# A change to a kernel

A Trainium2 kernel in Tile. Each change is traced through the code before it is run; then its result is given, and at the end why.

## The inputs

From the reference program:

~~~python
kernel_name = 'mk_gnn_resnorm_d2_gnn_r16_d9120f'
def setup_inputs(seed: int=0):
    np.random.seed(seed)
    _w = jnp.asarray
    def _rec_inputs():
        import jax
        import jax.numpy as jnp
        _gk = jax.random.key(seed)
        x = -0.0003713 + 1 * jax.random.normal(jax.random.fold_in(_gk, 1), (6250, 256), jnp.float32)
        src = jax.random.randint(jax.random.fold_in(_gk, 2), (100000,), 0, 6250, jnp.int32)
        dst = jnp.minimum((6250 * jax.random.uniform(jax.random.fold_in(_gk, 3), (100000,)) ** 2.0).astype(jnp.int32), 99999)
        _o = jnp.argsort(dst, stable=True)
        src = src[_o]
        dst = dst[_o]
        edge_type_8 = jax.random.randint(jax.random.fold_in(_gk, 12), (100000,), 0, 8, jnp.int32)
        return (x, src, dst, edge_type_8)
    x, src, dst, edge_type_8 = _rec_inputs()
    def _L0_gnn_setup():
        import jax, jax.numpy as jnp
        import numpy as np
        N, E, D, R, L = (3125, 15625, 256, 8, 3)
        key = jax.random.key(seed)
        k = jax.random.split(key, 7)
        scale = 1.0 / np.sqrt(D)
        x = jax.random.normal(k[0], (N, D), dtype=jnp.float32)
        edge_index = jax.random.randint(k[1], (2, E), 0, N, dtype=jnp.int64)
        edge_type = jax.random.randint(k[2], (E,), 0, R, dtype=jnp.int64)
        W_rel = jax.random.normal(k[3], (L, R, D, D), dtype=jnp.float32) * scale
        W_root = jax.random.normal(k[4], (L, D, D), dtype=jnp.float32) * scale
        bias = jax.random.normal(k[5], (L, D), dtype=jnp.float32) * 0.02
        return {'x': x, 'edge_index': edge_index, 'edge_type': edge_type, 'W_rel': W_rel, 'W_root': W_root, 'bias': bias}
    _L0_gnn_all = _L0_gnn_setup()
    _L0_gnn_in = {k: v for k, v in _L0_gnn_all.items() if k in ('W_rel', 'W_root', 'bias')}
    del _L0_gnn_all
    def _L1_gnn_setup():
        import jax, jax.numpy as jnp
        import numpy as np
        N, IN_CH, HEADS, OUT_CH, E = (3125, 256, 4, 64, 50000)
        key = jax.random.key(seed)
        k1, k2, k3, k4, k5 = jax.random.split(key, 5)
        x = jax.random.normal(k1, (N, IN_CH), dtype=jnp.float32)
        edge_index = jax.random.randint(k2, (2, E), 0, N, dtype=jnp.int64)
        bw = float(np.sqrt(6.0 / (IN_CH + HEADS * OUT_CH)))
        ba = float(np.sqrt(6.0 / (HEADS + OUT_CH)))
        weight = jax.random.uniform(k3, (IN_CH, HEADS * OUT_CH), jnp.float32, -bw, bw)
        attn_l = jax.random.uniform(k4, (HEADS, OUT_CH), jnp.float32, -ba, ba)
        attn_r = jax.random.uniform(k5, (HEADS, OUT_CH), jnp.float32, -ba, ba)
        return {'x': x, 'edge_index': edge_index, 'weight': weight, 'attn_l': attn_l, 'attn_r': attn_r}
    _L1_gnn_all = _L1_gnn_setup()
    _L1_gnn_in = {k: v for k, v in _L1_gnn_all.items() if k in ('weight', 'attn_l', 'attn_r')}
    del _L1_gnn_all
    return {'x': x, 'src': src, 'dst': dst, 'edge_type_8': edge_type_8, 'L0_gnn_W_rel': _L0_gnn_in['W_rel'], 'L0_gnn_W_root': _L0_gnn_in['W_root'], 'L0_gnn_bias': _L0_gnn_in['bias'], 'L1_gnn_weight': _L1_gnn_in['weight'], 'L1_gnn_attn_l': _L1_gnn_in['attn_l'], 'L1_gnn_attn_r': _L1_gnn_in['attn_r']}
~~~

## The kernel

This version passes the check below.

~~~python
import math
from contextlib import ExitStack
import concourse.bass as bass
import concourse.tile as tile
from concourse import bass_isa, mybir
from concourse.bass import ds
from concourse.masks import make_identity
from concourse._compat import with_exitstack
F32 = mybir.dt.float32
I32 = mybir.dt.int32
AF = mybir.ActivationFunctionType
ALU = mybir.AluOpType
AX = mybir.AxisListType
PSUM = bass.MemoryType.PSUM
DRAM = bass.MemoryType.DRAM
DVE = mybir.EngineType.DVE
P = 128
EPS = 1e-5
GT = 4
NS = (4, 3)
PAD = 32
MARGIN = 800
AHEAD = 4
LEAD = 6
GWIN = 256
GK = 8
GCW = 512
class Plan:
    def __init__(self, N, E, R):
        self.N, self.E = N, E
        self.NT = (N + P - 1) // P
        self.T = (E + P - 1) // P
        self.CH = (self.T + P - 1) // P
        self.W = []
        for c in range(self.CH):
            f = min(1.0, (c + 1) * P * P / E)
            step = 2.0 * N * f / E
            self.W.append(min(PAD, math.ceil(P * step + 5 * math.sqrt(P) * step + 2)))
        self.WMAX = max(self.W)
        self.TM = min(range(self.T // 2 - 16, self.T // 2 + 16),
                      key=lambda t: (len(self.shared(t)), abs(t - self.T / 2)))
    def reach(self, tiles):
        return {j for t in tiles for j in range(self.touched(t)[0], self.touched(t)[1] + 1)}
    def shared(self, tm):
        return self.reach(range(tm)) & self.reach(range(tm, self.T))
    def order(self):
        g = [list(range(k, min(k + GT, self.T))) for k in range(0, self.T, GT)][::-1]
        a = [[t for t in k if t >= self.TM] for k in g if k[-1] >= self.TM]
        b = [[t for t in k if t < self.TM] for k in g if k[0] < self.TM]
        n = max(1, len(b) - LEAD)
        seq, k = [], 0
        for i, g in enumerate(b):
            while k < len(a) and k * n <= i * len(a):
                seq.append((0, a[k]))
                k += 1
            seq.append((1, g))
        return seq + [(0, g) for g in a[k:]]
    def high(self, t):
        return max(self.N * ((P * (t + 1) + MARGIN) / self.E) ** 2, 127.0)
    def low(self, t):
        return self.N * (max(0.0, P * t - MARGIN) / self.E) ** 2 - 1.0
    def touched(self, t):
        hi = self.high(t)
        return (max(0, math.floor((self.low(t) - 1) / P)),
                0 if hi == 127.0 else min(self.NT - 1, math.floor((hi + 1) / P)))
@with_exitstack
def kernel_body(
    ctx: ExitStack,
    tc: tile.TileContext,
    x: bass.AP,
    src: bass.AP,
    dst: bass.AP,
    edge_type: bass.AP,
    w_rel: bass.AP,
    w_root: bass.AP,
    bias: bass.AP,
    weight: bass.AP,
    attn_l: bass.AP,
    attn_r: bass.AP,
    out: bass.AP,
):
    nc = tc.nc
    N, D = x.shape
    E = src.shape[0]
    L, R = w_rel.shape[0], w_rel.shape[1]
    H, DH = attn_l.shape
    KC = D // P
    pl = Plan(N, E, R)
    NT, T, CH, WMAX = pl.NT, pl.T, pl.CH, pl.WMAX
    LAST = N - (NT - 1) * P
    assert R * WMAX * KC <= 512 and E >= NT * P and NT <= P
    const = ctx.enter_context(tc.tile_pool(name="const", bufs=1))
    dram = ctx.enter_context(tc.tile_pool(name="dram", bufs=1, space=DRAM))
    xs = [x] + [dram.tile([N, D], F32, name=f"x{l}") for l in range(1, L)]
    flag = const.tile([1, 1], I32, name="flag")
    fast(tc, const, pl, x, xs, src, dst, edge_type, w_rel, w_root, bias, weight,
         attn_l, attn_r, out, flag)
    bad = nc.values_load(flag[0:1, 0:1], min_val=0, max_val=4 * T)
    with tc.If(bad > 0):
        general(tc, x, src, dst, edge_type, w_rel, w_root, bias, weight, attn_l, attn_r, out)
def fast(tc, const, pl, x, xs, src, dst, edge_type, w_rel, w_root, bias, weight,
         attn_l, attn_r, out, flag):
    nc = tc.nc
    N, D = x.shape
    E = src.shape[0]
    L, R = w_rel.shape[0], w_rel.shape[1]
    H, DH = attn_l.shape
    KC = D // P
    NT, T, CH, WMAX = pl.NT, pl.T, pl.CH, pl.WMAX
    KR = KC * R
    with ExitStack() as top:
        tab = top.enter_context(tc.tile_pool(name="tab", bufs=1))
        ident = tab.tile([P, P], F32, name="ident")
        idx = tab.tile([P, CH * P], I32, name="idx")
        key = tab.tile([P, CH * P], F32, name="key")
        pos = tab.tile([1, CH * P], I32, name="pos")
        iota_p = tab.tile([P, 1], F32, name="iota_p")
        eps = tab.tile([P, 1], F32, name="eps")
        bias_b = tab.tile([P, L, D], F32, name="bias_b")
        w1x = tab.tile([P, KC, D + 2 * H], F32, name="w1x")
        altab = tab.tile([P, NT, H], F32, name="altab")
        psi = top.enter_context(tc.tile_pool(name="psi", bufs=1, space=PSUM))
        iota = psi.tile([P, R * WMAX], F32, name="iota")
        dram = top.enter_context(tc.tile_pool(name="lanes", bufs=1, space=DRAM))
        lane = dram.tile([NT * P], I32, name="lane")
        with tc.tile_pool(name="ps_p", bufs=2, space=PSUM) as ps_p:
            tables(tc, pl, ps_p, src, dst, edge_type, ident, idx, key, pos, iota, iota_p,
                   lane, flag, R, H)
        y = dram.tile([NT * P, D], F32, name="y")
        with ExitStack() as s:
            wp = s.enter_context(tc.tile_pool(name="wp", bufs=2))
            sp = s.enter_context(tc.tile_pool(name="sp", bufs=1))
            mp = s.enter_context(tc.tile_pool(name="mp", bufs=8))
            op = s.enter_context(tc.tile_pool(name="op", bufs=AHEAD + 2))
            xp = s.enter_context(tc.tile_pool(name="xp", bufs=3))
            ps_w = s.enter_context(tc.tile_pool(name="ps_w", bufs=5, space=PSUM))
            ps_d = s.enter_context(tc.tile_pool(name="ps_d", bufs=1, space=PSUM))
            ps_t = s.enter_context(tc.tile_pool(name="ps_t", bufs=1, space=PSUM))
            S = [sp.tile([P, KR, n * P + PAD], F32, name=f"S{f}") for f, n in enumerate(NS)]
            hold = {j: sp.tile([P, KR, P], F32, name=f"hold{j}") for j in sorted(pl.shared(pl.TM))}
            nc.vector.memset(eps, EPS)
            for t in S:
                nc.scalar.memzero(t)
            nc.sync.dma_start(bias_b, bias.rearrange("l d -> (l d)").partition_broadcast(P))
            fold_weights(tc, xp, w1x, weight, attn_l, attn_r)
            def load_w(l):
                wr = wp.tile([P, KC, R, D], F32, name="wr")
                wo = wp.tile([P, KC, D], F32, name="wo")
                for k in range(KC):
                    nc.scalar.dma_start(
                        wr[:, k], w_rel[l, :, k * P:(k + 1) * P, :].rearrange("r p e -> p r e"))
                    nc.scalar.dma_start(wo[:, k], w_root[l, k * P:(k + 1) * P, :])
                return wr, wo
            groups = pl.order()
            ready = {}
            for i, (f, g) in enumerate(groups):
                for j in pl.reach(g):
                    ready[f, j] = i
            with tc.manual_schedule():
                nxt = load_w(0)
                for l in range(L):
                    wr, wo = nxt
                    if l + 1 < L:
                        nxt = load_w(l + 1)
                    layer(tc, pl, l, l == L - 1, groups, ready, S, hold, idx, key, pos, iota, ident,
                          wr, wo, bias_b, x, xs, eps, w1x, altab, y,
                          mp, op, xp, ps_w, ps_d, ps_t, H)
        attention(tc, pl, lane, dst, idx, iota_p, ident, eps, w1x, altab, y, out, H)
def tables(tc, pl, ps_t, src, dst, edge_type, ident, idx, key, pos, iota, iota_p, lane, flag,
           R, H):
    nc = tc.nc
    E, NT, T, CH, WMAX = pl.E, pl.NT, pl.T, pl.CH, pl.WMAX
    TF = E // P
    with tc.tile_pool(name="prep", bufs=1) as prep:
        make_identity(nc, ident)
        row = prep.tile([P, R * WMAX], F32, name="row")
        nc.gpsimd.iota(row, pattern=[[1, R * WMAX]], base=0, channel_multiplier=0,
                       allow_small_or_imprecise_dtypes=True)
        nc.gpsimd.iota(iota_p, pattern=[[0, 1]], base=0, channel_multiplier=1,
                       allow_small_or_imprecise_dtypes=True)
        tn = prep.tile([P, CH], F32, name="tn")
        nc.gpsimd.iota(tn, pattern=[[P, CH]], base=0, channel_multiplier=1,
                       allow_small_or_imprecise_dtypes=True)
        nc.scalar.copy(iota, row)
        raw, flt = [], []
        for i, (a, eng) in enumerate(((src, nc.sync), (dst, nc.scalar), (edge_type, nc.sync))):
            r = prep.tile([P, CH, P], I32, name=f"raw{i}")
            nc.vector.memset(r[:, CH - 1], 0)
            n = TF - (CH - 1) * P
            if n:
                eng.dma_start(r[:n, CH - 1],
                              a[(CH - 1) * P * P:TF * P].rearrange("(p k) -> p k", k=P))
            if TF < T:
                eng.dma_start(r[n:n + 1, CH - 1], a[E - P:E].unsqueeze(0))
            if CH > 1:
                for c0, c1 in ((CH - 2, CH - 1), (0, CH - 2)):
                    if c1 > c0:
                        eng.dma_start(r[:, c0:c1], a[c0 * P * P:c1 * P * P].rearrange(
                            "(c p k) -> p c k", p=P, k=P))
            raw.append(r)
            flt.append(prep.tile([P, CH, P], F32, name=f"flt{i}"))
        sf, df, tf = flt
        parts = [(max(0, CH - 2), CH)]
        while parts[-1][0]:
            parts.append((max(0, parts[-1][0] - 4), parts[-1][0]))
        def turned(o, f, c0, c1):
            pt = ps_t.tile([P, 4 * P], F32, name="pt")
            for c in range(c0, c1):
                nc.tensor.transpose(pt[:, (c - c0) * P:(c - c0 + 1) * P], f[:, c], ident)
            nc.vector.tensor_copy(o[:, c0 * P:c1 * P], pt[:, :(c1 - c0) * P])
        for c0, c1 in parts:
            nc.vector.tensor_copy(sf[:, c0:c1], raw[0][:, c0:c1])
            turned(idx, sf, c0, c1)
        wm = prep.tile([P, CH], F32, name="wm")
        for c in range(CH):
            nc.vector.memset(wm[:, c:c + 1], float(pl.W[c] - 1))
        lim = float(pl.N) / float(E) ** 2
        most = prep.tile([P, CH], F32, name="most")
        nc.vector.tensor_scalar(most, tn, float(P), float(P + MARGIN), op0=ALU.mult, op1=ALU.add)
        nc.vector.tensor_tensor(most, most, most, ALU.mult)
        nc.vector.tensor_scalar(most, most, lim, float(P - 1), op0=ALU.mult, op1=ALU.max)
        nc.vector.tensor_tensor(most, most, wm, ALU.subtract)
        least = prep.tile([P, CH], F32, name="least")
        nc.vector.tensor_scalar(least, tn, float(P), float(-MARGIN), op0=ALU.mult, op1=ALU.add)
        nc.vector.tensor_scalar(least, least, 0.0, None, op0=ALU.max)
        nc.vector.tensor_tensor(least, least, least, ALU.mult)
        nc.vector.tensor_scalar(least, least, lim, -1.0, op0=ALU.mult, op1=ALU.add)
        nc.vector.tensor_scalar(least, least, 0.0, None, op0=ALU.max)
        lo = prep.tile([P, CH], F32, name="lo")
        hi = prep.tile([P, CH], F32, name="hi")
        posf = prep.tile([P, CH], F32, name="posf")
        qt = prep.tile([P, CH], F32, name="qt")
        at = prep.tile([P, CH], F32, name="at")
        def remainder(o, c0, c1, n):
            nc.vector.tensor_copy(o, at[:, c0:c1])
            for k in range(1, (NT - 1) // n + 1):
                nc.vector.tensor_scalar(qt[:, c0:c1], at[:, c0:c1], float(k * n * P),
                                        float(-n * P), op0=ALU.is_ge, op1=ALU.mult)
                nc.vector.tensor_tensor(o, o, qt[:, c0:c1], ALU.add)
        def place(o, c0, c1):
            m0, m1 = pl.TM // P, (pl.TM + P - 1) // P
            if min(c1, m1) > c0:
                remainder(o[:, c0:min(c1, m1)], c0, min(c1, m1), NS[1])
            if c1 > max(c0, m1):
                remainder(o[:, max(c0, m1):c1], max(c0, m1), c1, NS[0])
            if m0 < m1 and c0 <= m0 < c1:
                up = prep.tile([P, 1], F32, name="up")
                m = prep.tile([P, 1], F32, name="m")
                remainder(up, m0, m1, NS[0])
                nc.vector.tensor_scalar(m, tn[:, m0:m1], float(pl.TM) - 0.5, None, op0=ALU.is_gt)
                nc.vector.tensor_tensor(up, up, o[:, m0:m1], ALU.subtract)
                nc.vector.scalar_tensor_tensor(o[:, m0:m1], up, m, o[:, m0:m1],
                                               op0=ALU.mult, op1=ALU.add)
        for c0, c1 in parts:
            nc.vector.tensor_copy(df[:, c0:c1], raw[1][:, c0:c1])
            nc.scalar.copy(tf[:, c0:c1], raw[2][:, c0:c1])
            nc.vector.tensor_reduce(lo[:, c0:c1], df[:, c0:c1], AX.X, ALU.min)
            nc.vector.tensor_tensor(
                sf[:, c0:c1], df[:, c0:c1],
                lo[:, c0:c1].unsqueeze(2).to_broadcast([P, c1 - c0, P]), ALU.subtract)
            for c in range(c0, c1):
                nc.vector.scalar_tensor_tensor(sf[:, c], tf[:, c], float(pl.W[c]), sf[:, c],
                                               op0=ALU.mult, op1=ALU.add)
            turned(key, sf, c0, c1)
            nc.vector.tensor_tensor(at[:, c0:c1], lo[:, c0:c1], least[:, c0:c1], ALU.max)
            nc.vector.tensor_tensor(at[:, c0:c1], at[:, c0:c1], most[:, c0:c1], ALU.min)
            place(posf, c0, c1)
            pr = ps_t.tile([P, 4 * P], F32, name="pt")
            for c in range(c0, c1):
                nc.tensor.matmul(pr[0:1, (c - c0) * P:(c - c0 + 1) * P], posf[:, c:c + 1], ident,
                                 start=True, stop=True)
            nc.vector.tensor_copy(pos[0:1, c0 * P:c1 * P], pr[0:1, :(c1 - c0) * P])
        if TF < T:
            nc.vector.memset(key[:P - (E - TF * P), T - 1:T], -1.0)
        lane_i = prep.tile([P, P], I32, name="lane_i")
        nc.vector.tensor_scalar(lane_i, raw[0][:, 0], P - 1, None, op0=ALU.bitwise_and)
        nc.sync.dma_start(lane.rearrange("(t k) -> t k", k=P), lane_i[:NT])
        nc.vector.tensor_reduce(hi, df, AX.X, ALU.max)
        a = prep.tile([P, CH], F32, name="a")
        b = prep.tile([P, CH], F32, name="b")
        bad = prep.tile([P, CH], F32, name="bad")
        nc.vector.tensor_tensor(a, hi, lo, ALU.subtract)
        nc.vector.tensor_tensor(bad, a, wm, ALU.is_gt)
        nc.vector.tensor_tensor(a, lo, most, ALU.is_gt)
        nc.vector.tensor_tensor(bad, bad, a, ALU.add)
        nc.vector.tensor_tensor(a, least, lo, ALU.is_gt)
        nc.vector.tensor_tensor(bad, bad, a, ALU.add)
        nc.vector.tensor_scalar(a, hi, float(P) - 0.5, None, op0=ALU.is_gt)
        nc.vector.tensor_scalar(b, tn, float(NT) - 0.5, None, op0=ALU.is_lt)
        nc.vector.tensor_tensor(a, a, b, ALU.mult)
        nc.vector.tensor_tensor(bad, bad, a, ALU.add)
        nc.vector.tensor_scalar(b, tn, float(T) - 0.5, None, op0=ALU.is_lt)
        nc.vector.tensor_tensor(bad, bad, b, ALU.mult)
        tot = prep.tile([P, 1], F32, name="tot")
        one = prep.tile([P, P], F32, name="one")
        nc.vector.memset(one, 1.0)
        nc.vector.tensor_reduce(tot, bad, AX.X, ALU.add)
        pf = ps_t.tile([P, 4 * P], F32, name="pt")
        nc.tensor.matmul(pf[:, 0:1], one, tot, start=True, stop=True)
        nc.vector.tensor_copy(flag, pf[0:1, 0:1])
def fold_weights(tc, xp, w1x, weight, attn_l, attn_r):
    nc = tc.nc
    D = weight.shape[0]
    H, DH = attn_l.shape
    KC = D // P
    nc.sync.dma_start(w1x[:, :, :D], weight.rearrange("(k p) e -> p k e", p=P))
    with tc.tile_pool(name="fold", bufs=1) as fp:
        for i, a in enumerate((attn_r, attn_l)):
            ab = fp.tile([P, D], F32, name="ab")
            pr = fp.tile([P, KC, D], F32, name="pr")
            nc.sync.dma_start(ab, a.rearrange("h d -> (h d)").partition_broadcast(P))
            nc.vector.tensor_tensor(pr, w1x[:, :, :D], ab.unsqueeze(1).to_broadcast([P, KC, D]),
                                    ALU.mult)
            for k in range(KC):
                nc.vector.tensor_reduce(w1x[:, k, D + i * H:D + (i + 1) * H],
                                        pr[:, k].rearrange("p (h d) -> p h d", h=H), AX.X, ALU.add)
def layer(tc, pl, l, final, groups, ready, S, hold, idx, key, pos, iota, ident, wr, wo, bias_b, x, xs,
          eps, w1x, altab, y, mp, op, xp, ps_w, ps_d, ps_t, H):
    nc = tc.nc
    N, D = x.shape
    KC = D // P
    R = wr.shape[2]
    NT = pl.NT
    LAST = N - (NT - 1) * P
    NG = len(groups)
    table = xs[l]
    done = ([], [])
    late = {j for f, j in ready if f == 0}
    def rows(j):
        return P if j < NT - 1 else LAST
    def onehot(i):
        g = groups[i][1]
        w = R * pl.W[g[0] // P]
        oh = op.tile([P, GT, R * pl.WMAX], F32, name="oh")
        nc.vector.tensor_tensor(
            oh[:, :len(g), :w], iota[:, :w].unsqueeze(1).to_broadcast([P, len(g), w]),
            key[:, g[0]:g[-1] + 1].unsqueeze(2).to_broadcast([P, len(g), w]), ALU.is_equal)
        return oh
    def places(i):
        f, g = groups[i]
        _, v = nc.values_load_multi_w_load_instructions(
            pos[0:1, g[0]:g[-1] + 1], engines=[DVE], min_val=0, max_val=NS[f] * P - 1,
            skip_runtime_bounds_check_because="a remainder of the ring's size")
        return v
    def gather(i):
        g = groups[i][1]
        msg = mp.tile([P, GT, D], F32, name="msg")
        for q, t in enumerate(g):
            nc.gpsimd.indirect_dma_start(
                out=msg[:, q, :], out_offset=None, in_=table,
                in_offset=bass.IndirectOffsetOnAxis(ap=idx[:, t:t + 1], axis=0))
        return msg
    def windows(i, msg, oh):
        g = groups[i][1]
        w = R * pl.W[g[0] // P]
        nb = 512 // (KC * w)
        nb = 4 if nb >= 4 else 2 if nb >= 2 else 1
        res = []
        for n, (q, t) in enumerate(reversed(list(enumerate(g)))):
            if n % nb == 0:
                pb = ps_w.tile([P, 512], F32, name="pw")
            pw = pb[:, (n % nb) * KC * w:(n % nb + 1) * KC * w]
            for k in range(KC):
                nc.tensor.matmul(pw[:, k * w:(k + 1) * w], msg[:, q, k * P:(k + 1) * P],
                                 oh[:, q, :w], start=True, stop=True)
            res.append((q, t, pw))
        return res
    def add(i, wins, vals):
        f, g = groups[i]
        n = NS[f]
        W = pl.W[g[0] // P]
        for q, t, pw in wins:
            a, b = pl.touched(t)
            o = S[f][:, :, ds(vals[q], W)]
            ins = nc.vector.tensor_tensor(
                o, o, pw.rearrange("p (a b) -> p a b", b=W), ALU.add)
            for j in done[f][-n:]:
                assert j > b
                if all((j - m) % n for m in range(a, b + 1)):
                    tc.declare_no_dep(ins.ins, group=f"used{l}_{f}_{j}",
                                      reason="the window lies in other node tiles of the ring")
            for h, j in ready:
                assert (h != f or j <= b or j in done[f]
                        or j % n not in [m % n for m in range(a, b + 1)])
    def load_rows(j):
        n = rows(j)
        t = xp.tile([P, D], F32, name="xin", bufs=4)
        if n < P:
            nc.vector.memset(t, 0.0)
        nc.sync.dma_start(t[:n], table[j * P:j * P + n, :])
        return t
    def turn(t):
        pt = ps_t.tile([P, 4 * P], F32, name="pt")
        for k in range(KC):
            nc.tensor.transpose(pt[:, k * P:(k + 1) * P], t[:, k * P:(k + 1) * P], ident)
        xT = xp.tile([P, KC, P], F32, name="xT", bufs=4)
        nc.scalar.copy(xT.rearrange("p k n -> p (k n)"), pt[:, :D])
        return xT
    def fold(f, j):
        n = NS[f]
        if j % n == 0 and j:
            nc.vector.tensor_tensor(S[f][:, :, :PAD], S[f][:, :, :PAD], S[f][:, :, n * P:],
                                    ALU.add)
            nc.vector.memset(S[f][:, :, n * P:], 0.0)
    def cols(f, j):
        at = (j % NS[f]) * P
        return S[f][:, :, at:at + P]
    def keep(j):
        i = nc.scalar.copy(hold[j], cols(1, j))
        tc.add_to_no_dep_group(f"used{l}_1_{j}", i.ins)
        done[1].append(j)
        clear(1, j)
    def dense(f, j, xT):
        pd = ps_d.tile([P, 512], F32, name="pd")
        s = cols(f, j)
        for k in range(KC):
            nc.tensor.matmul(pd[:, :D], xT[:, k], wo[:, k], start=(k == 0), stop=False)
        for k in range(KC):
            for r in range(R):
                i = nc.tensor.matmul(pd[:, :D], s[:, k * R + r], wr[:, k, r],
                                     start=False, stop=(k == KC - 1 and r == R - 1))
                tc.add_to_no_dep_group(f"used{l}_{f}_{j}", i.ins)
        done[f].append(j)
        return pd
    def clear(f, j):
        i = nc.scalar.memzero(cols(f, j))
        tc.add_to_no_dep_group(f"used{l}_{f}_{j}", i.ins)
    def finish(j, pd):
        n = rows(j)
        nc.vector.tensor_tensor(pd[:, :D], pd[:, :D], bias_b[:, l], ALU.add)
        if not final:
            h = xp.tile([P, D], F32, name="h")
            nc.scalar.activation(h, pd[:, :D], AF.Relu)
            nc.sync.dma_start(xs[l + 1][j * P:j * P + n, :], h[:n])
            return
        xin = xp.tile([P, D], F32, name="xres")
        if n < P:
            nc.vector.memset(xin, 0.0)
        nc.sync.dma_start(xin[:n], x[j * P:j * P + n, :])
        z = xp.tile([P, D], F32, name="z")
        nc.vector.scalar_tensor_tensor(z, pd[:, :D], 0.0, xin, op0=ALU.max, op1=ALU.add)
        st = xp.tile([P, 6], F32, name="st")
        mv = xp.tile([P, 2], F32, name="mv")
        rs = xp.tile([P, 1], F32, name="rs")
        nc.vector.bn_stats(st, z)
        nc.vector.bn_aggr(mv, st)
        nc.scalar.activation(rs, mv[:, 1:2], AF.Sqrt, bias=eps)
        nc.vector.reciprocal(rs, rs)
        yt = xp.tile([P, D], F32, name="yt")
        nc.vector.tensor_scalar(yt, z, mv[:, 0:1], rs, op0=ALU.subtract, op1=ALU.mult)
        nc.sync.dma_start(y[j * P:(j + 1) * P, :], yt)
        return yt
    def logits(j, yt):
        yT = turn(yt)
        pt = ps_t.tile([P, 4 * P], F32, name="pt")
        for k in range(KC):
            nc.tensor.matmul(pt[:, :H], yT[:, k], w1x[:, k, D + H:D + 2 * H],
                             start=(k == 0), stop=(k == KC - 1))
        nc.vector.tensor_copy(altab[:, j], pt[:, :H])
    last = {}
    for (f, j), i in ready.items():
        if f == 0 or j not in late:
            last[j] = (i, f)
    fetch = {}
    for j, (i, f) in last.items():
        fetch.setdefault(max(0, i - 5), []).append(j)
    early = {}
    for j, (i, f) in last.items():
        early.setdefault(max(0, i - 2), []).append(j)
    held, turned, xTs = {}, [], {}
    ohs = [onehot(i) for i in range(min(AHEAD, NG))]
    fin, log = [], []
    for i in range(NG + 5):
        for j in sorted(fetch.get(i, []), reverse=True):
            held[j] = load_rows(j)
        if i < NG:
            msg = gather(i)
            vals = places(i)
        if i + AHEAD < NG:
            ohs.append(onehot(i + AHEAD))
        for j, yt in [t for k, t in log if k <= i - 2]:
            logits(j, yt)
        log = [(k, t) for k, t in log if k > i - 2]
        for f, j, pd in fin:
            yt = finish(j, pd)
            clear(f, j)
            if final:
                log.append((i, (j, yt)))
        fin = []
        if i < NG:
            wins = windows(i, msg, ohs.pop(0))
        for f, j, xT in turned[:1]:
            fin.append((f, j, dense(f, j, xT)))
        turned = turned[1:]
        if i < NG:
            add(i, wins, vals)
        for j in sorted(early.get(i, []), reverse=True):
            xTs[j] = turn(held.pop(j))
        for f, j in sorted((k for k, r in ready.items() if r == i), key=lambda k: -k[1]):
            fold(f, j)
            if f == 1 and j in late:
                keep(j)
                continue
            if j in hold:
                nc.vector.tensor_tensor(cols(f, j), cols(f, j), hold[j], ALU.add)
            turned.append((f, j, xTs.pop(j)))
    assert not (turned or fin or log or held or xTs)
def layernorm(nc, pool, o, z, n, eps, tag):
    st = pool.tile([P, n, 6], F32, name=f"st_{tag}")
    mv = pool.tile([P, n, 2], F32, name=f"mv_{tag}")
    rs = pool.tile([P, n], F32, name=f"rs_{tag}")
    for t in range(n):
        nc.vector.bn_stats(st[:, t], z[:, t])
        nc.vector.bn_aggr(mv[:, t], st[:, t])
    nc.scalar.activation(rs, mv[:, :, 1], AF.Sqrt, bias=eps)
    nc.vector.reciprocal(rs, rs)
    for t in range(n):
        nc.vector.tensor_scalar(o[:, t], z[:, t], mv[:, t, 0:1], rs[:, t:t + 1],
                                op0=ALU.subtract, op1=ALU.mult)
def store(nc, out, o, j0, g):
    N = out.shape[0]
    NT = (N + P - 1) // P
    last = N - (NT - 1) * P
    full = g if j0 + g < NT or last == P else g - 1
    if full:
        nc.sync.dma_start(
            out[j0 * P:(j0 + full) * P, :].rearrange("(t p) d -> p t d", p=P), o[:, :full])
    if full < g:
        nc.sync.dma_start(out[(j0 + full) * P:N, :], o[:last, full])
def softmax(nc, a, s, m, g, H):
    nc.vector.scalar_tensor_tensor(a, s, 0.01, s, op0=ALU.mult, op1=ALU.max)
    nc.vector.tensor_reduce(m, a, AX.X, ALU.max)
    nc.vector.tensor_tensor(a, a, m.unsqueeze(2).to_broadcast([P, g, H]), ALU.subtract)
    nc.scalar.activation(a, a, AF.Exp)
    nc.vector.tensor_reduce(m, a, AX.X, ALU.add)
    nc.vector.reciprocal(m, m)
    nc.vector.tensor_tensor(a, a, m.unsqueeze(2).to_broadcast([P, g, H]), ALU.mult)
def attention(tc, pl, lane, dst, idx, iota_p, ident, eps, w1x, altab, y, out, H):
    nc = tc.nc
    NT = pl.NT
    D = y.shape[1]
    KC = D // P
    DH = D // H
    TW = D + H
    G = 7
    with ExitStack() as s:
        q1 = s.enter_context(tc.tile_pool(name="q1", bufs=1))
        q2 = s.enter_context(tc.tile_pool(name="q2", bufs=2))
        ps_1 = s.enter_context(tc.tile_pool(name="ps_1", bufs=3, space=PSUM))
        ps_2 = s.enter_context(tc.tile_pool(name="ps_2", bufs=3, space=PSUM))
        hi_i = q1.tile([P, NT], I32, name="hi_i")
        hi_f = q1.tile([P, NT], F32, name="hi_f")
        row = q1.tile([P, NT], F32, name="row")
        mask = q1.tile([P, NT, NT], F32, name="mask")
        nc.vector.tensor_scalar(hi_i, idx[:, :NT], 7, None, op0=ALU.arith_shift_right)
        nc.vector.tensor_copy(hi_f, hi_i)
        nc.gpsimd.iota(row, pattern=[[1, NT]], base=0, channel_multiplier=0,
                       allow_small_or_imprecise_dtypes=True)
        nc.vector.tensor_tensor(mask, row.unsqueeze(1).to_broadcast([P, NT, NT]),
                                hi_f.unsqueeze(2).to_broadcast([P, NT, NT]), ALU.is_equal)
        y0 = q1.tile([P, D], F32, name="y0")
        nc.sync.dma_start(y0, y[:P, :])
        py = ps_1.tile([P, 512], F32, name="p1")
        for k in range(KC):
            nc.tensor.transpose(py[:, k * P:(k + 1) * P], y0[:, k * P:(k + 1) * P], ident)
        yT = q1.tile([P, KC, P], F32, name="yT")
        nc.scalar.copy(yT.rearrange("p k n -> p (k n)"), py[:, :D])
        px = ps_1.tile([P, 512], F32, name="p1")
        for k in range(KC):
            nc.tensor.matmul(px[:, :TW], yT[:, k], w1x[:, k, :TW],
                             start=(k == 0), stop=(k == KC - 1))
        xt = q1.tile([P, TW], F32, name="xt")
        nc.scalar.copy(xt, px[:, :TW])
        for j0 in range(0, NT, G):
            g = min(G, NT - j0)
            yg = q2.tile([P, G, D], F32, name="yg")
            nc.sync.dma_start(
                yg[:, :g], y[j0 * P:(j0 + g) * P, :].rearrange("(t p) d -> p t d", p=P))
            oh = []
            for i, a in enumerate((lane, dst)):
                ib = q2.tile([P, G * P], I32, name=f"ib{i}")
                nc.sync.dma_start(ib[:, :g * P], a[j0 * P:(j0 + g) * P].partition_broadcast(P))
                o = q2.tile([P, G * P], F32, name=f"oh{i}")
                nc.vector.tensor_scalar(o[:, :g * P], ib[:, :g * P], iota_p, None,
                                        op0=ALU.is_equal)
                oh.append(o)
            gx = q2.tile([P, G, TW], F32, name="gx")
            ga = q2.tile([P, G, H], F32, name="ga")
            for t in range(g):
                pa = ps_1.tile([P, 512], F32, name="p1")
                nc.tensor.matmul(pa[:, :NT * H], oh[0][:, t * P:(t + 1) * P],
                                 altab.rearrange("p a h -> p (a h)"), start=True, stop=True)
                pb = ps_2.tile([P, 512], F32, name="p2")
                nc.tensor.matmul(pb[:, :TW], oh[1][:, t * P:(t + 1) * P], xt,
                                 start=True, stop=True)
                nc.scalar.copy(gx[:, t], pb[:, :TW])
                sel = q2.tile([P, NT, H], F32, name="sel")
                nc.vector.tensor_tensor(
                    sel, pa[:, :NT * H].rearrange("p (a h) -> p a h", h=H),
                    mask[:, j0 + t].unsqueeze(2).to_broadcast([P, NT, H]), ALU.mult)
                nc.vector.tensor_reduce(ga[:, t], sel.rearrange("p a h -> p h a"), AX.X, ALU.add)
            sc = q2.tile([P, G, H], F32, name="sc")
            a = q2.tile([P, G, H], F32, name="a")
            m = q2.tile([P, G], F32, name="m")
            nc.vector.tensor_tensor(sc[:, :g], ga[:, :g], gx[:, :g, D:], ALU.add)
            softmax(nc, a[:, :g], sc[:, :g], m[:, :g], g, H)
            pd = q2.tile([P, G, H, DH], F32, name="pd")
            td = q2.tile([P, G, DH], F32, name="td")
            nc.vector.tensor_tensor(
                pd[:, :g], gx[:, :g, :D].rearrange("p g (h d) -> p g h d", h=H),
                a[:, :g].unsqueeze(3).to_broadcast([P, g, H, DH]), ALU.mult)
            nc.vector.tensor_reduce(td[:, :g], pd[:, :g].rearrange("p g h d -> p g d h"),
                                    AX.X, ALU.add)
            nc.gpsimd.tensor_tensor(
                pd[:, :g], yg[:, :g].rearrange("p g (h d) -> p g h d", h=H),
                td[:, :g].unsqueeze(2).to_broadcast([P, g, H, DH]), ALU.add)
            z = pd.rearrange("p g h d -> p g (h d)")
            st = q2.tile([P, G, 6], F32, name="st")
            mv = q2.tile([P, G, 2], F32, name="mv")
            rs = q2.tile([P, G], F32, name="rs")
            nb = q2.tile([P, G], F32, name="nb")
            for t in range(g):
                nc.vector.bn_stats(st[:, t], z[:, t])
                nc.vector.bn_aggr(mv[:, t], st[:, t])
            nc.scalar.activation(rs[:, :g], mv[:, :g, 1], AF.Sqrt, bias=eps)
            nc.vector.reciprocal(rs[:, :g], rs[:, :g])
            nc.vector.scalar_tensor_tensor(nb[:, :g], mv[:, :g, 0], -1.0, rs[:, :g],
                                           op0=ALU.mult, op1=ALU.mult)
            o = q2.tile([P, G, D], F32, name="o")
            for t in range(g):
                nc.scalar.activation(o[:, t], z[:, t], AF.Identity, bias=nb[:, t:t + 1],
                                     scale=rs[:, t:t + 1])
            store(nc, out, o, j0, g)
def general(tc, x, src, dst, edge_type, w_rel, w_root, bias, weight, attn_l, attn_r, out):
    nc = tc.nc
    N, D = x.shape
    E = src.shape[0]
    L, R = w_rel.shape[0], w_rel.shape[1]
    H, DH = attn_l.shape
    KC = D // P
    NT = (N + P - 1) // P
    NP = NT * P
    EB = P * GK
    NB = (E + EB - 1) // EB
    NFB = E // EB
    TP = (E - NFB * EB) // GK
    assert TP * GK == E - NFB * EB
    LAST = N - (NT - 1) * P
    AW = NP + GWIN
    TW = D + H
    CW = GCW
    with ExitStack() as ctx:
        const = ctx.enter_context(tc.tile_pool(name="gconst", bufs=1))
        dram = ctx.enter_context(tc.tile_pool(name="gdram", bufs=1, space=DRAM))
        ident = const.tile([P, P], F32, name="gident")
        make_identity(nc, ident)
        iota = const.tile([P, GWIN], F32, name="giota")
        nc.gpsimd.iota(iota, pattern=[[1, GWIN]], base=0, channel_multiplier=0,
                       allow_small_or_imprecise_dtypes=True)
        eps = const.tile([P, 1], F32, name="geps")
        nc.vector.memset(eps, EPS)
        bias_sb = const.tile([P, L, KC], F32, name="gbias")
        with nc.allow_non_contiguous_dma("768 biases"):
            nc.scalar.dma_start(bias_sb, bias.rearrange("l (k p) -> p l k", p=P))
        xr = dram.tile([N * R, D], F32, name="xr")
        tab = dram.tile([N, TW], F32, name="gtab")
        tab_l = dram.tile([N, H], F32, name="gtab_l")
        agg_pool = ctx.enter_context(tc.tile_pool(name="aggp", bufs=1))
        agg = agg_pool.tile([P, KC, AW], F32, name="agg")
        nc.vector.memset(agg[:, :, NP:], 0.0)
        def load_x(t, c0, nt):
            full = nt if c0 + nt < NT or LAST == P else nt - 1
            if full < nt:
                nc.vector.memset(t[:, full, :], 0.0)
                nc.sync.dma_start(t[:LAST, full, :], x[(c0 + full) * P:N, :])
            if full:
                nc.sync.dma_start(
                    t[:, :full, :],
                    x[c0 * P:(c0 + full) * P, :].rearrange("(t p) d -> p t d", p=P))
        with ExitStack() as s:
            idxp = s.enter_context(tc.tile_pool(name="gidxp", bufs=1))
            wp = s.enter_context(tc.tile_pool(name="gw", bufs=1))
            p2 = s.enter_context(tc.tile_pool(name="gp2", bufs=2))
            ps_t = s.enter_context(tc.tile_pool(name="gps_t", bufs=2, space=PSUM))
            ps_m = s.enter_context(tc.tile_pool(name="gps_m", bufs=3, space=PSUM))
            ps_w = s.enter_context(tc.tile_pool(name="gps_w", bufs=2, space=PSUM))
            idx = idxp.tile([P, NB, GK], I32, name="gidx_t")
            rel = idxp.tile([P, NB, GK], F32, name="grel")
            lo_i = idxp.tile([P, NB], I32, name="glo_i")
            more_i = idxp.tile([P, NB], I32, name="gmore_i")
            def load_edges(t, a, fill):
                nc.vector.memset(t[:, NB - 1:, :], fill)
                nc.scalar.dma_start(
                    t[:, :NFB, :], a[:NFB * EB].rearrange("(b p k) -> p b k", p=P, k=GK))
                if TP:
                    nc.scalar.dma_start(
                        t[:TP, NFB, :], a[NFB * EB:].rearrange("(p k) -> p k", k=GK))
            with tc.tile_pool(name="gprep", bufs=1) as prep:
                ty = prep.tile([P, NB, GK], I32, name="gty")
                dsti = prep.tile([P, NB, GK], I32, name="gdsti")
                load_edges(idx, src, 0)
                load_edges(ty, edge_type, 0)
                load_edges(dsti, dst, -1)
                nc.vector.tensor_scalar(idx, idx, float(R), None, op0=ALU.mult)
                nc.vector.tensor_tensor(idx, idx, ty, ALU.add)
                nc.vector.tensor_copy(rel, dsti)
                mm = prep.tile([P, 2, NB], F32, name="gmm")
                mx = prep.tile([P, 2, NB], F32, name="gmx")
                tmp = prep.tile([P, NB, GK], F32, name="gtmp")
                nc.vector.tensor_scalar(tmp, rel, 0.0, 1.0e6, op0=ALU.is_lt, op1=ALU.mult)
                nc.vector.tensor_tensor(tmp, tmp, rel, ALU.add)
                nc.vector.tensor_scalar(tmp, tmp, -1.0, None, op0=ALU.mult)
                nc.vector.tensor_reduce(mm[:, 0], tmp, AX.X, ALU.max)
                nc.vector.tensor_reduce(mm[:, 1], rel, AX.X, ALU.max)
                nc.gpsimd.partition_all_reduce(
                    mx.rearrange("p a b -> p (a b)"), mm.rearrange("p a b -> p (a b)"),
                    P, bass_isa.ReduceOp.max)
                nc.vector.tensor_scalar(mx[:, 0], mx[:, 0], -1.0, None, op0=ALU.mult)
                nc.vector.tensor_scalar(mx, mx, 0.0, float(NP - 1), op0=ALU.max, op1=ALU.min)
                nc.vector.tensor_tensor(
                    rel, rel, mx[:, 0].unsqueeze(2).to_broadcast([P, NB, GK]), ALU.subtract)
                nc.vector.tensor_copy(lo_i, mx[:, 0])
                nc.vector.tensor_tensor(mm[:, 0], mx[:, 1], mx[:, 0], ALU.subtract)
                nc.vector.tensor_scalar(mm[:, 0], mm[:, 0], 0.0, None, op0=ALU.max)
                nc.vector.tensor_copy(more_i, mm[:, 0])
                nc.vector.tensor_scalar(more_i, more_i, GWIN.bit_length() - 1, None,
                                        op0=ALU.arith_shift_right)
            def dense(l, wr, wo):
                for c in range((NP + CW - 1) // CW):
                    n0 = c * CW
                    cw = min(CW, NP - n0)
                    nt = cw // P
                    xT = p2.tile([P, KC, CW], F32, name="gxT")
                    if l == 0:
                        xin = p2.tile([P, CW // P, D], F32, name="gxin")
                        load_x(xin, n0 // P, nt)
                        for t in range(nt):
                            pt = ps_t.tile([P, KC, P], F32, name="gpt")
                            for k in range(KC):
                                nc.tensor.transpose(pt[:, k], xin[:, t, k * P:(k + 1) * P], ident)
                            nc.vector.tensor_copy(xT[:, :, t * P:(t + 1) * P], pt)
                    else:
                        for k in range(KC):
                            nc.scalar.activation(xT[:, k, :cw], agg[:, k, n0:n0 + cw], AF.Relu,
                                                 bias=bias_sb[:, l - 1, k:k + 1])
                    for o in range(KC):
                        pr = ps_m.tile([P, CW], F32, name="gpm")
                        for k in range(KC):
                            nc.tensor.matmul(pr[:, :cw], wo[:, k, o * P:(o + 1) * P],
                                             xT[:, k, :cw], start=(k == 0), stop=(k == KC - 1))
                        nc.vector.tensor_copy(agg[:, o, n0:n0 + cw], pr[:, :cw])
                    for t in range(nt):
                        j = n0 // P + t
                        rows = P if j < NT - 1 else LAST
                        st = p2.tile([P, R, D], F32, name="gst")
                        for q in range(R // 2):
                            pm = ps_m.tile([P, CW], F32, name="gpm")
                            for k in range(KC):
                                nc.tensor.matmul(pm, xT[:, k, t * P:(t + 1) * P],
                                                 wr[:, k, 2 * q:2 * q + 2, :],
                                                 start=(k == 0), stop=(k == KC - 1))
                            nc.vector.tensor_copy(
                                st[:, 2 * q:2 * q + 2, :].rearrange("p r d -> p (r d)"), pm)
                        nc.sync.dma_start(
                            xr[j * P * R:(j * P + rows) * R, :].rearrange("(n r) d -> n r d", r=R),
                            st[:rows])
            def edges():
                with tc.For_i(0, NB) as b:
                    more = nc.values_load(more_i[0:1, ds(b, 1)], min_val=0, max_val=NP // GWIN)
                    lo = nc.values_load(lo_i[0:1, ds(b, 1)], engines=[DVE],
                                        min_val=0, max_val=NP - 1)
                    ib = p2.tile([P, GK], I32, name="gib")
                    rb = p2.tile([P, GK], F32, name="grb")
                    nc.vector.tensor_copy(ib, idx[:, ds(b, 1), :].rearrange("p b k -> p (b k)"))
                    nc.vector.tensor_copy(rb, rel[:, ds(b, 1), :].rearrange("p b k -> p (b k)"))
                    msg = p2.tile([P, GK, D], F32, name="gmsg")
                    for k in range(GK):
                        nc.gpsimd.indirect_dma_start(
                            out=msg[:, k, :], out_offset=None, in_=xr,
                            in_offset=bass.IndirectOffsetOnAxis(ap=ib[:, k:k + 1], axis=0))
                    with tc.For_i(0, more + 1) as i:
                        at = nc.s_assert_within(lo + i * GWIN, 0, NP - 1)
                        oh = p2.tile([P, GK, GWIN], F32, name="goh")
                        nc.vector.tensor_tensor(
                            oh, iota.unsqueeze(1).to_broadcast([P, GK, GWIN]),
                            rb.unsqueeze(2).to_broadcast([P, GK, GWIN]), ALU.is_equal)
                        pw = ps_w.tile([P, KC, GWIN], F32, name="gpw")
                        for o in range(KC):
                            for k in range(GK):
                                nc.tensor.matmul(pw[:, o], msg[:, k, o * P:(o + 1) * P], oh[:, k],
                                                 start=(k == 0), stop=(k == GK - 1))
                        nc.vector.tensor_tensor(agg[:, :, ds(at, GWIN)], agg[:, :, ds(at, GWIN)],
                                                pw, ALU.add)
                        nc.vector.tensor_scalar(rb, rb, float(-GWIN), None, op0=ALU.add)
            for l in range(L):
                wr = wp.tile([P, KC, R, D], F32, name="gwr")
                wo = wp.tile([P, KC, D], F32, name="gwo")
                for k in range(KC):
                    nc.sync.dma_start(
                        wr[:, k], w_rel[l, :, k * P:(k + 1) * P, :].rearrange("r p e -> p r e"))
                    nc.sync.dma_start(wo[:, k], w_root[l, k * P:(k + 1) * P, :])
                dense(l, wr, wo)
                edges()
        hold = ctx.enter_context(tc.tile_pool(name="ghold", bufs=1))
        q1 = ctx.enter_context(tc.tile_pool(name="gq1", bufs=1))
        q2 = ctx.enter_context(tc.tile_pool(name="gq2", bufs=2))
        ps_a = ctx.enter_context(tc.tile_pool(name="gps_a", bufs=2, space=PSUM))
        w_sb = hold.tile([P, KC, D], F32, name="gw_sb")
        nc.sync.dma_start(w_sb, weight.rearrange("(k p) e -> p k e", p=P))
        attn = hold.tile([P, 2, D], F32, name="gattn")
        for i, a in enumerate((attn_l, attn_r)):
            nc.sync.dma_start(attn[:, i], a.rearrange("h d -> (h d)").partition_broadcast(P))
        y = hold.tile([P, NT, D], F32, name="gy")
        gidx = hold.tile([P, 2, NT], I32, name="ggidx")
        for i, a in enumerate((src, dst)):
            ei = q1.tile([NT, P], I32, name="gei")
            ef = q1.tile([NT, P], F32, name="gef")
            nc.vector.memset(ei, 0)
            if NT > 1:
                nc.sync.dma_start(ei[:NT - 1], a[:(NT - 1) * P].rearrange("(t p) -> t p", p=P))
            nc.sync.dma_start(ei[NT - 1:NT, :LAST], a[(NT - 1) * P:N].unsqueeze(0))
            nc.vector.tensor_copy(ef, ei)
            pe = ps_a.tile([P, NT], F32, name="gpe")
            nc.tensor.transpose(pe, ef, ident[:NT, :NT])
            nc.vector.tensor_copy(gidx[:, i], pe)
        for j in range(NT):
            rows = P if j < NT - 1 else LAST
            xin = q2.tile([P, 1, D], F32, name="gxin2")
            load_x(xin, j, 1)
            hT = q2.tile([P, KC, P], F32, name="ghT")
            for k in range(KC):
                nc.scalar.activation(hT[:, k], agg[:, k, j * P:(j + 1) * P], AF.Relu,
                                     bias=bias_sb[:, L - 1, k:k + 1])
            z = q2.tile([P, 1, D], F32, name="gz")
            ph = ps_a.tile([P, KC, P], F32, name="gph")
            for k in range(KC):
                nc.tensor.transpose(ph[:, k], hT[:, k], ident)
            nc.vector.tensor_tensor(z[:, 0], xin[:, 0], ph.rearrange("p k d -> p (k d)"), ALU.add)
            layernorm(nc, q2, y[:, j:j + 1], z, 1, eps, "ga")
            py = ps_a.tile([P, KC, P], F32, name="gph")
            for k in range(KC):
                nc.tensor.transpose(py[:, k], y[:, j, k * P:(k + 1) * P], ident)
            yT = q2.tile([P, KC, P], F32, name="gyT")
            nc.scalar.copy(yT, py)
            px = ps_a.tile([P, D], F32, name="gpx")
            for k in range(KC):
                nc.tensor.matmul(px, yT[:, k], w_sb[:, k], start=(k == 0), stop=(k == KC - 1))
            tb = q2.tile([P, TW], F32, name="gtb")
            nc.scalar.copy(tb[:, :D], px)
            pr = q2.tile([P, 2, D], F32, name="gpr")
            al = q2.tile([P, H], F32, name="gal")
            nc.vector.tensor_tensor(pr, tb[:, :D].unsqueeze(1).to_broadcast([P, 2, D]), attn,
                                    ALU.mult)
            nc.vector.tensor_reduce(al, pr[:, 0].rearrange("p (h d) -> p h d", h=H), AX.X, ALU.add)
            nc.vector.tensor_reduce(tb[:, D:], pr[:, 1].rearrange("p (h d) -> p h d", h=H),
                                    AX.X, ALU.add)
            nc.sync.dma_start(tab[j * P:j * P + rows, :], tb[:rows])
            nc.sync.dma_start(tab_l[j * P:j * P + rows, :], al[:rows])
        for j in range(NT):
            gx = q2.tile([P, 1, TW], F32, name="ggx")
            ga = q2.tile([P, 1, H], F32, name="gga")
            nc.gpsimd.indirect_dma_start(
                out=gx[:, 0, :], out_offset=None, in_=tab,
                in_offset=bass.IndirectOffsetOnAxis(ap=gidx[:, 1, j:j + 1], axis=0))
            nc.gpsimd.indirect_dma_start(
                out=ga[:, 0, :], out_offset=None, in_=tab_l,
                in_offset=bass.IndirectOffsetOnAxis(ap=gidx[:, 0, j:j + 1], axis=0))
            sc = q2.tile([P, 1, H], F32, name="gs")
            a = q2.tile([P, 1, H], F32, name="ga_")
            m = q2.tile([P, 1], F32, name="gm")
            nc.vector.tensor_tensor(sc, ga, gx[:, :, D:], ALU.add)
            softmax(nc, a, sc, m, 1, H)
            pd = q2.tile([P, 1, H, DH], F32, name="gpd")
            td = q2.tile([P, 1, DH], F32, name="gtd")
            nc.vector.tensor_tensor(
                pd, gx[:, :, :D].rearrange("p g (h d) -> p g h d", h=H),
                a.unsqueeze(3).to_broadcast([P, 1, H, DH]), ALU.mult)
            nc.vector.tensor_reduce(td, pd.rearrange("p g h d -> p g d h"), AX.X, ALU.add)
            nc.vector.tensor_tensor(
                pd, y[:, j:j + 1].rearrange("p g (h d) -> p g h d", h=H),
                td.unsqueeze(2).to_broadcast([P, 1, H, DH]), ALU.add)
            o = q2.tile([P, 1, D], F32, name="go")
            layernorm(nc, q2, o, pd.rearrange("p g h d -> p g (h d)"), 1, eps, "gb")
            store(nc, out, o, j, 1)
_INS = ["x", "src", "dst", "edge_type_8", "L0_gnn_W_rel", "L0_gnn_W_root", "L0_gnn_bias",
        "L1_gnn_weight", "L1_gnn_attn_l", "L1_gnn_attn_r"]
def kernel(**inputs):
    import numpy as _np
    import concourse.bacc as _bacc
    from concourse.bass_utils import run_bass_kernel_spmd as _run
    nc = _bacc.Bacc("TRN2", target_bir_lowering=False, num_devices=1)
    arrays, args = {}, []
    for name in _INS:
        a = _np.ascontiguousarray(inputs[name])
        arrays[f"in_{name}_dram"] = a
        args.append(nc.dram_tensor(f"in_{name}_dram", a.shape, mybir.dt.from_np(a.dtype),
                                   kind="ExternalInput").ap())
    shape = inputs["x"].shape
    args.append(nc.dram_tensor("out_0_dram", shape, F32, kind="ExternalOutput").ap())
    with tile.TileContext(nc) as tc:
        kernel_body(tc, *args)
    r = _run(nc, [arrays], core_ids=[0])
    return r.results[0]["out_0_dram"]
~~~

## The check

Each version is built for the chip and then run in the instruction-level simulator with its race detector on. The run must end, and the outputs must be finite and agree with the reference within bounds. A version can fail by a data race, a semaphore race, a deadlock, NaN or inf, wrong values, a read of memory that it has not written, or a refusal by the build. The simulator fills memory that was never written with NaN and refuses most reads of bytes that still belong to an earlier tile. Tile gives a tile its slot at its first write; tiles of one tag take their slots in the order in which the code first writes them, while other ready work may be reordered; a deadlock over slots is found when the kernel is built. The race detector takes semaphore waits and drains, with what follows from them, as order. Queue order serves between TensorE's matmuls and transposes, except in the row-tile case below; on another engine it does not order a compute instruction's write after an earlier compute instruction's read, whatever the distance. It also counts as data races, when nothing orders them, two engines on one PSUM bank and 32-partition quadrant, reads included; two matmuls from different row tiles of one tiling mode into one bank and quadrant; and two Pool instructions in which different Q7 cores both read or both write the same 16 partitions, the cores being counted from each operand's start partition. A wait on an engine's compute instruction covers its earlier compute instructions. Most reads of SBUF or PSUM bytes last written under another tensor's name are refused, padding included.

## Change 1, to the kernel above

~~~diff
--- before.py
+++ after.py
@@ -20,6 +20,7 @@
 NS = (4, 3)
 PAD = 32
 MARGIN = 800
+PIECE = 6
 AHEAD = 4
 LEAD = 6
 GWIN = 256
@@ -415,13 +416,17 @@
         s = cols(f, j)
         for k in range(KC):
             nc.tensor.matmul(pd[:, :D], xT[:, k], wo[:, k], start=(k == 0), stop=False)
+            yield
         for k in range(KC):
             for r in range(R):
                 i = nc.tensor.matmul(pd[:, :D], s[:, k * R + r], wr[:, k, r],
                                      start=False, stop=(k == KC - 1 and r == R - 1))
                 tc.add_to_no_dep_group(f"used{l}_{f}_{j}", i.ins)
+                if k < KC - 1 or r < R - 1:
+                    yield
         done[f].append(j)
-        return pd
+        fin.append((f, j, pd))
+        yield
     def clear(f, j):
         i = nc.scalar.memzero(cols(f, j))
         tc.add_to_no_dep_group(f"used{l}_{f}_{j}", i.ins)
@@ -486,12 +491,15 @@
             clear(f, j)
             if final:
                 log.append((i, (j, yt)))
-        fin = []
+        fin.clear()
         if i < NG:
             wins = windows(i, msg, ohs.pop(0))
-        for f, j, xT in turned[:1]:
-            fin.append((f, j, dense(f, j, xT)))
-        turned = turned[1:]
+        n = PIECE * max(1, len(turned)) if i < NG else KC * (R + 1)
+        while turned and n > 0:
+            if next(turned[0], False) is False:
+                turned.pop(0)
+            else:
+                n -= 1
         if i < NG:
             add(i, wins, vals)
         for j in sorted(early.get(i, []), reverse=True):
@@ -503,7 +511,7 @@
                 continue
             if j in hold:
                 nc.vector.tensor_tensor(cols(f, j), cols(f, j), hold[j], ALU.add)
-            turned.append((f, j, xTs.pop(j)))
+            turned.append(dense(f, j, xTs.pop(j)))
     assert not (turned or fin or log or held or xTs)
 def layernorm(nc, pool, o, z, n, eps, tag):
     st = pool.tile([P, n, 6], F32, name=f"st_{tag}")
~~~

### Trace

1. Hunks in order.
   - `PIECE = 6` is a new constant.
   - `dense` becomes a generator that yields after each matmul into `pd` (pool `ps_d`, `bufs=1`). `done[f].append(j)` and `fin.append` now run at its end.
   - `fin = []` becomes `fin.clear()`.
   - One dense per trip is replaced by a loop with budget `n = PIECE * max(1, len(turned))`, or 18 after the last group.
   - `turned` now holds generators. No new tag, shape or semaphore appears.

2. Is `fin` shared correctly by closure? `fin.clear()` keeps the same list, `dense` appends to it, and the loop over `fin` has ended before it is cleared. The generator body, `ps_d.tile` included, runs only at its first `next`. This closes.

3. Count of yields: 2 for the root matmuls, 15 inside the relation loops (16 less the last), and one after `fin.append`, 18 in all = 3 × 6. `yield` gives None, so `is False` marks exhaustion only. An exhausted generator stays at the head of `turned` and counts in `len(turned)` until the next `next`. With one tile in the list, a dense takes exactly three trips, and its `finish` opens the fourth, before another dense starts.

4. The accumulation group of `pd` now spans trips, with `windows` and `turn` matmuls between. Those write `pw` and `pt`, in other pools and so in other banks. The Trainium skill's PSUM page says a start flag clears bits only over its own bank and quadrants, so the partial sum survives. The ending `stop=(k == KC - 1 and r == R - 1)` is unchanged.

5. Does the later `done` trip the assert in `add`? The plan's numbers are T=782, CH=7, NT=49. TM: a single shared tile (12) is possible at 394..396, and 394 is nearest 391. So there are 98 groups in ring 0 (group k starts at 780-4k) and 99 in ring 1 (group m starts at 392-4m). With `n = 93` the list runs a0,b0,a1,b1,..., with an extra a group near m=19, 38 and so on.
   - Ring 0: tile 48 is ready at the group of t=768 (k=3, i=6). Its pieces run at 7, 8, 9. Node tile 44, of the same residue, is first touched at t=756 (k=6, i=12).
   - Tile 47: ready i=10, done 13, reuse at i=16. Tile 46: ready 16, done 19, reuse 22.
   - For these tiles reuse comes about six trips after readiness, `done` about three and `clear` about four. Ring 1 advances half as fast or slower.
   No assert trips in the trips worked here, and overwriting before `clear` closes with the same margin.

6. Can a second dense start before `finish` of the first? That needs two live generators with fewer than `n` yields left in the first. The early meetings:
   - Tile 11 (ring 1) is ready at i=15 and tile 46 at i=16. At 16 tile 11 takes 6; at 17 `n`=12 and it takes its remaining 12. At 18 `finish(11)` comes first, then tile 46 starts. Aligned.
   - Tile 44 at i=24 and tile 10 at i=25: 6, then 12; aligned again. Tiles 37 (i=53) and 7 (i=54) do the same.

7. A later meeting, worked with `high(t)`:
   - Tile 35 (ring 0): `high` ≥ 4479 needs 128(t+1)+800 ≥ 84655 → t=655, group 652, k=32. It goes before b31, so i=63.
   - Tile 6 (ring 1): `high` ≥ 767 → 35031 → t=267, group 264, m=32. 34 a groups precede it, so i=66.
   - Tile 34 (ring 0): `high` ≥ 4351 → 83436 → t=645, group 644, k=34, before b33, so i=67.
   Trips: tile 35 takes 6 at 64, 65 and 66, and completes at 66. At 67 `finish(35)` runs; `turned` = [exhausted 35, 6], `n`=12, so tile 6 takes 12; tile 34 is appended. At 68 `turned` = [6, 34], `n`=12: tile 6 takes its last 6 and enters `fin`, its generator is popped, and tile 34 starts and takes the remaining 6. So `pd` of tile 34 gets its first write at trip 68, while `finish(6)` is issued only at trip 69.

8. What does the slot do? `ps_d` has one buffer, so the first matmul of tile 34 must wait for the release of tile 6's `pd`, which needs the readers in `finish(6)`. Does the queue order still let those run? In layers 0 and 1, trip 68 has no `early` entry (33 is ready at 73 and 5 at 79). Group 68 is b33, so its add touches `S[1]` while tile 34 reads `S[0]`. By engine queues alone `finish(6)` could still run there, with TensorE standing still. If slots are granted in strict program order the cycle already exists here; the printed lines do not show which.

9. The final layer settles it without that question. `finish(35)` at trip 67 logs (67, ...). At trip 69 the line `[t for k, t in log if k <= i - 2]` selects it, so `logits(35)` is issued before `finish(6)`.
   - Its `turn` puts transposes on TensorE behind tile 34's six matmuls.
   - Its `nc.vector.tensor_copy(altab[:, j], pt[:, :H])` needs those results.
   - `finish(6)` begins on VectorE behind that copy: `nc.vector.tensor_tensor(pd[:, :D], pd[:, :D], bias_b[:, l], ALU.add)`, then `scalar_tensor_tensor(z, ...)`, the last reader of `pd`.
   The Trainium skill's TensorE page gives MATMULs program order and VectorE strict FIFO. The chain is: matmul of 34 waits for the release of `pd` 6; that waits for VectorE's `z`; that waits for the `altab` copy; that waits for transposes behind the matmul of 34. The chain closes on itself. All of it lies inside `tc.manual_schedule()`, so the written order is taken as the queue order.

10. Remaining places: `xT` has four slots and is now held longer, which could only add waits of the same kind. The no-dependency groups name a tile only after its last matmul, so adds during an unfinished dense keep their full dependency. No race appears there.

11. Weighing: values, zero regions and ring reuse look sound. The fault met on every schedule that keeps the written order is the one-slot `pd` claimed for tile 34 at trip 68 before tile 6's `pd` is read. The forecast is a slot deadlock found at build.

Verdict before the run: it deadlocks (chance of passing: 6 in 100).

### Result

The version deadlocked.

~~~text
DeadlockException: Deadlock detected!
Tile msg_22868 (needed by I-22871, InstDMACopy from kernel.py::350) is waiting for a slot of tag 'msg' (without tag= or offset=, a tile's tag is its name) of pool 'mp' (bufs=8); all of that tag's slots are held by msg_22450, msg_22521, msg_22565, msg_22637, msg_22675, msg_22726, msg_22773, msg_22824.
Tile pd_22439 (needed by I-22440, InstMatmult from kernel.py::418) is waiting for a slot of tag 'pd' (without tag= or offset=, a tile's tag is its name) of pool 'ps_d' (bufs=1); all of that tag's slots are held by pd_22380.
If the tiles on a line above must be live at the same time, raise bufs= for their tag or give some of them another tag.
  line 908, in kernel: with tile.TileContext(nc) as tc:
~~~

## Trying a fix

Steps 7 to 9 found this fault. Tile pd_22439, wanted at line 418, finds the single slot of tag 'pd' held by pd_22380. The eight held 'msg' slots fit gathers running ahead of the stalled TensorE. The budget loop must leave a completed dense for its finish before starting another.

~~~diff
--- before.py
+++ after.py
@@ -496,5 +496,5 @@
             wins = windows(i, msg, ohs.pop(0))
         n = PIECE * max(1, len(turned)) if i < NG else KC * (R + 1)
-        while turned and n > 0:
+        while turned and n > 0 and not fin:
             if next(turned[0], False) is False:
                 turned.pop(0)
~~~

A non-empty fin now ends the loop, so every finish is written before the next pd and its queue cycle is gone; PSUM space is unchanged. A following dense may start one trip later. With two tiles listed it still completes about three trips after readiness, against about six or more before ring reuse. The last tile still has its 18 yields at trip 197 and logits at 200. The remaining risk is an unworked crowding of the four xT slots. Chance of passing: 88 in 100.

The patched version passed the check.

The pass confirms that stopping at a completed dense removes the cycle; it does not show that the layer was the final one, and the patched version was not run on a chip. The patch cures the fault and keeps the pieces. It gives up only the budget left over when a dense ends. A second `pd` buffer would need a bank from another pool: `psi`, `ps_w`, `ps_d` and `ps_t` already take eight.

## Why change 1 failed

The deciding rule is that a one-slot tile is granted again only after its last use, here the read in `finish`, set against the written order that `tc.manual_schedule()` keeps on TensorE and VectorE. Before the change, `turned[:1]` emitted one whole dense per trip, and the next trip issued its `finish` ahead of any new dense. The message does not print the return path; likely it is the one in step 9.

On a chip. The build stops while the instructions are being ordered, so no program exists and nothing reaches a chip.

The trace in hindsight. The trace's forecast was right, and step 9 decided it, on the meeting that step 7 computed. Recounted, tile 35 is ready at 63, tile 6 at 66 and tile 34 at 67. Tile 6 takes 12 matmuls at trip 67 and 6 at 68, and tile 34 takes 6 at 68. The message names no node tile and no layer.

Step 10 is loosely worded: `add_to_no_dep_group` names the tile at each relation matmul, and it is `done`, appended only at the end, that keeps `declare_no_dep` from naming an unfinished tile. Its remark on `xT` bore no fault: the patched version passed with the four slots.

Step 8's doubt, "If slots are granted in strict program order", is answered as far as the message goes: `msg` tiles written later in the code hold slots past the blocked matmul, so other engines ran ahead and a cycle through the queues is needed. Step 9 took the written order as queue order from `tc.manual_schedule()`, whose definition is not printed; the result agrees with it.

To carry over. When whole work items become generators advanced by a budget, check whether one trip can end one item and start the next; with a one-buffer accumulator under a written schedule, the old item's last read must be issued before the new item's first write if work queued behind that write stands before the read.
